# A change to a kernel

A Trainium2 kernel in raw Bass. Each change is traced through the code before it is run; then its result is given, and at the end why.

## The inputs

From the reference program:

~~~python
kernel_name = 'mk_decoder_postln_d2_seqx_r4_8d17c4'
~~~

The reference program's inputs, by name, type and shape:

~~~text
x: float32 [8, 256, 256]
ctx_768: float32 [8, 256, 192]
mask_BxS_bf1: bool [8, 256]
mask_BxS2_bf1: bool [8, 256]
L0_attn_in_proj_w: float32 [1024, 256]
L0_attn_conv_w: float32 [512, 1, 4]
L0_attn_conv_b: float32 [512]
L0_attn_x_proj_w: float32 [33, 512]
L0_attn_dt_proj_w: float32 [512, 1]
L0_attn_dt_proj_b: float32 [512]
L0_attn_A_log: float32 [512, 16]
L0_attn_D: float32 [512]
L0_attn_out_proj_w: float32 [256, 512]
L0_xattn_Wq: float32 [256, 512]
L0_xattn_Wk: float32 [192, 512]
L0_xattn_Wv: float32 [192, 512]
L0_xattn_Wo: float32 [512, 256]
L0_xattn_bo: float32 [256]
L0_ffn_gate_w: float32 [16, 256]
L0_ffn_w1: float32 [16, 256, 1024]
L0_ffn_w2: float32 [16, 1024, 256]
L1_attn_ln1_scale: float32 [256]
L1_attn_ln1_bias: float32 [256]
L1_attn_wq: float32 [256, 16, 16]
L1_attn_wk: float32 [256, 16, 16]
L1_attn_wv: float32 [256, 16, 16]
L1_attn_wo: float32 [16, 16, 256]
L1_attn_ln2_scale: float32 [256]
L1_attn_ln2_bias: float32 [256]
L1_attn_w1: float32 [256, 1024]
L1_attn_b1: float32 [1024]
L1_attn_w2: float32 [1024, 256]
L1_attn_b2: float32 [256]
L1_xattn_Wq: float32 [256, 128]
L1_xattn_Wk: float32 [192, 128]
L1_xattn_Wv: float32 [192, 256]
L1_xattn_W_film_in: float32 [256, 512]
L1_xattn_b_film_in: float32 [512]
L1_xattn_W_film_out: float32 [256, 512]
L1_xattn_b_film_out: float32 [512]
L1_xattn_g_norm_in: float32 [256]
L1_xattn_b_norm_in: float32 [256]
L1_xattn_g_norm_out: float32 [256]
L1_xattn_b_norm_out: float32 [256]
L1_xattn_g_ffn: float32 [256]
L1_xattn_b_ffn: float32 [256]
L1_xattn_W1: float32 [256, 1024]
L1_xattn_b1: float32 [1024]
L1_xattn_W2: float32 [1024, 256]
L1_xattn_b2: float32 [256]
L1_xattn_log_dt: float32 [256]
L1_xattn_A_re: float32 [256, 64]
L1_xattn_A_im: float32 [256, 64]
L1_xattn_C_re: float32 [256, 64]
L1_xattn_C_im: float32 [256, 64]
L1_xattn_D_skip: float32 [256]
L1_xattn_mod_gate: float32 []
L1_ffn_w_q: float32 [256, 2048]
L1_ffn_bn_gamma: float32 [2048]
L1_ffn_bn_beta: float32 [2048]
L1_ffn_keys: float32 [8, 64, 2, 128]
L1_ffn_down_embed: float32 [4096, 256]
L1_ffn_up_embed: float32 [4096, 256]
~~~

## The kernel

This version passes the check below. Parts that the changes do not touch are left out, as marked.

~~~python
from contextlib import ExitStack, contextmanager
import numpy as np
import concourse.bass as bass
from concourse import mybir
P = 128
B, S, D = 8, 256, 256
T = B * S
NT = T // P
KD = D // P
G4 = 512
F32 = mybir.dt.float32
BF16 = mybir.dt.bfloat16
# ... lines 13 to 21 left out
        self.eng, self.sem, self.n, self.base = eng, sem, 0, 0
# ... lines 23 to 40 left out
class Stage:
# ... lines 42 to 49 left out
    def sb(self, name, shape, dt=F32):
        return self.ctx.enter_context(self.nc.sbuf_tensor(f"{self.name}_{name}", shape, dt))
    def ps(self, name, shape, dt=F32):
        return self.ctx.enter_context(self.nc.psum_tensor(f"{self.name}_{name}", shape, dt))
    def sem(self, name):
        self.semaphores.append(self.nc.alloc_semaphore(f"{self.name}_{name}"))
        return self.semaphores[-1]
# ... lines 57 to 70 left out
    def sb(self, name, shape, dt=F32):
        return self.buffers.enter_context(self.nc.sbuf_tensor(f"{self.name}_{name}", shape, dt, side="right"))
# ... lines 73 to 100 left out
def add_row(pool, x, row):
    return pool.tensor_tensor(x[:], x[:], row[:].rearrange("p (o d) -> p o d", o=1).to_broadcast([P, NT, D]), ALU.add)
def products(nc, name, jobs, loads, dve_only=False, ahead=(), beside=None):
    with Stage(nc, name) as st:
        BANKS = 8
        ring = st.ps("ring", [P, BANKS, 512])
# ... lines 107 to 154 left out
def copy_out(eng, out, product):
    if len(out.shape) == 3:
        product = product.rearrange("p (a b) -> p a b", a=out.shape[1])
    if eng.engine == mybir.EngineType.Activation:
        return eng.activation(out, product, ACT.Copy)
    return eng.tensor_copy(out, product)
def finish_norm(nc, name, X, XT, ident, residual, total=None, base=None, out=None, also=None, eps=EPS5,
# ... lines 162 to 166 left out
    with Stage(nc, name) as st:
        R = st.ps("R", [P, RB, 512])
        TP = st.ps("TP", [P, 2, 512])
# ... lines 170 to 181 left out
        with st.block() as block:
# ... lines 183 to 200 left out
            def _(v):
                ch = Chain(v, dve_chain)
                for t in range(NT + 1):
                    u = t - 1
                    if t < NT:
                        v.wait_ge(residual_ready, t + 1)
                        v.tensor_tensor(total(t), R[:, t % RB, 0:D], base(t), ALU.add).then_inc(residual_read, 1)
# ... lines 208 to 210 left out
                    if t < NT:
# ... lines 212 to 215 left out
                        if also:
                            added = ch.mark(v.tensor_tensor(also(t), also(t), total(t), ALU.add))
# ... lines 218 to 223 left out
            if affine is not None:
                @block.gpsimd
                def _(pool):
# ... lines 227 to 229 left out
                    for t in range(NT):
                        pool.wait_ge(normed, t + 1)
                        ch.link(pool.tensor_tensor(out(t), out(t), affine[:, 0, :], ALU.mult))
                        pool.tensor_tensor(out(t), out(t), affine[:, 1, :], ALU.add)
            @block.scalar
            def _(act):
                for t in range(NT + 2):
# ... lines 237 to 239 left out
                    if t >= 2 and XT is not None:
                        u = t - 2
                        act.wait_ge(turned, u + 1)
                        if scale is None:
                            act.activation(XT[:, :, u * P:(u + 1) * P], TP[:, u % 2, 0:D].rearrange("p (k n) -> p k n", k=KD),
                                           ACT.Copy).then_inc(turned_read, 1)
# ... lines 246 to 254 left out
        self.x, self.out, self.ident = x, out, ident
# ... lines 256 to 284 left out
def norm_only(nc, name, x, out, XT, ident, base=None, eps=EPS5, scale=None, bias=None, loads=None, ahead=(),
              beside=None, store=None):
    with Stage(nc, name) as st:
        TP = st.ps("TP", [P, 4, 512])
# ... lines 289 to 301 left out
        with st.block() as block:
            @block.sync
            def _(sp):
# ... lines 305 to 310 left out
                if store:
                    result, stored = store
                    tiles_out = result.rearrange("b (h p) d -> p (b h) d", p=P)
                    for g in range(NT // GT):
                        sp.wait_ge(normed_dve, (g + 1) * (GT - 1))
                        sp.wait_ge(normed_pool, g + 1)
                        tiles = slice(g * GT, (g + 1) * GT)
# ... lines 318 to 320 left out
            def _(v):
# ... lines 322 to 324 left out
                for g in range(NT // GT + 1):
                    if g < NT // GT:
                        tiles = slice(g * GT, (g + 1) * GT)
                        if base is not None:
                            ch.link(v.tensor_tensor(x[:, tiles, :], x[:, tiles, :], base[:, tiles, :], ALU.add))
# ... lines 330 to 337 left out
                    if g:
                        tiles = slice((g - 1) * GT, g * GT)
# ... lines 340 to 371 left out
            def _(act):
                if loads:
                    loads.wait(act)
                for g in range(NT // GT + 1):
                    if g < NT // GT:
                        tiles = slice(g * GT, (g + 1) * GT)
                        act.wait_ge(stats_ready, g + 1)
                        act.activation(RS[:, tiles], MV[:, tiles, 1], ACT.Sqrt, bias=ident[:, eps:eps + 1]).then_inc(std_ready, 1)
                    if g and XT is not None:
                        for t in range((g - 1) * GT, g * GT):
                            act.wait_ge(turned, t + 1)
                            tok = slice(t * P, (t + 1) * P)
                            if scale is None:
                                act.activation(XT[:, :, tok], TP[:, t % 4, 0:D].rearrange("p (k n) -> p k n", k=KD),
                                               ACT.Copy).then_inc(turned_read, 1)
                            else:
                                for k in range(KD):
                                    ins = act.activation(XT[:, k, tok], TP[:, t % 4, k * P:(k + 1) * P], ACT.Identity,
                                                         scale=scale[:, k:k + 1], bias=bias[:, k:k + 1])
                                ins.then_inc(turned_read, 1)
DI, DS, DC = 512, 16, 4
NCH = DI // P
HALF = T // 2
NPASS = NCH * 2
BF16_ONE = 0x3F80
def stage_mamba(nc, io, X, XT, ident, KF, inputs):
    with ExitStack() as outer:
        U = outer.enter_context(nc.sbuf_tensor("mamba_U", [P, NPASS, HALF], F32))
        WO = outer.enter_context(nc.sbuf_tensor("mamba_WO", [P, NCH, D], F32))
        with Stage(nc, "mamba") as st:
            DU = st.sb("DU", [P, NPASS, HALF])
            E = st.sb("E", [P, NPASS, HALF])
            BC = st.sb("BC", [96, T], BF16)
            WD = st.sb("WD", [P, NCH, P])
            WBC = st.sb("WBC", [P, NCH, 96])
            SEL = st.sb("SEL", [96, 2 * DS, P], BF16)
            CW = st.sb("CW", [P, NCH, DC])
            VEC = st.sb("VEC", [P, 4, NCH])
            AA = st.sb("AA", [P, NPASS, DS])
            DV = st.sb("DV", [P, NPASS])
            with Stage(nc, "mamba_in") as s2:
                W = s2.sb("W", [P, KD, 2 * DI])
                SIL = s2.sb("SIL", [P, 2, G4])
                CV = s2.sb("CV", [P, 2, G4])
                R1 = s2.sb("R1", [96, 2, G4])
                MID = s2.sb("MID", [96, G4], BF16)
                UP = s2.ps("UP", [P, 2, G4])
                ZP = s2.ps("ZP", [P, 2, G4])
                PP = s2.ps("PP", [P, G4])
                DP = s2.ps("DP", [P, G4])
# ... lines 422 to 433 left out
                NG = T // G4
                def group(buf, c, g):
                    return buf[:, 2 * c + g // 2, (g % 2) * G4:(g % 2 + 1) * G4]
                with s2.block() as block:
                    @block.sync
                    def _(sp):
# ... lines 440 to 443 left out
                        sp.dma_start(SEL[:].bitcast(mybir.dt.uint16), io["sel_bc"]).then_inc(loaded, 16)
# ... lines 445 to 453 left out
                    def _(pe):
                        pe.wait_ge(w_loaded, 16)
                        def project(g):
                            if g == 0:
                                pe.wait_ge(loaded, NLOAD)
                            pe.wait_ge(gated, (g + 1) * NCH)
                            if g:
                                pe.wait_ge(bc_read, g)
                                pe.wait_ge(exp_ready, g * NCH)
                            for dst, w, m in ((PP, WBC, 96), (DP, WD, P)):
                                for c in range(NCH):
                                    ins = pe.matmul(dst[0:m, :], w[:, c, :], group(U, c, g), start=(c == 0), stop=(c == NCH - 1))
                            ins.then_inc(proj_ready, 1)
                        for g in range(NG):
                            for c in range(NCH):
                                if c == 2 and g:
                                    project(g - 1)
                                n = g * NCH + c
# ... lines 472 to 474 left out
                                for dst, col in ((UP, c * P), (ZP, DI + c * P)):
                                    for k in range(KD):
                                        ins = pe.matmul(dst[:, n % 2, :], W[:, k, col:col + P], XT[:, k, g * G4:(g + 1) * G4],
# ... lines 478 to 481 left out
                    def _(act):
                        act.wait_ge(loaded, NLOAD)
                        act.activation(AA[:], AA[:], ACT.Exp).then_inc(a_exp, 1)
                        def steps(g):
                            act.wait_ge(proj_ready, g + 1)
                            for c in range(NCH):
                                act.activation(group(E, c, g), DP[:], ACT.Exp, scale=VEC[:, 1, c:c + 1],
                                               bias=VEC[:, 2, c:c + 1]).then_inc(exp_ready, 1)
                        for g in range(NG):
                            for c in range(NCH):
                                n = g * NCH + c
# ... lines 493 to 499 left out
                    @block.vector
                    def _(v):
                        ch = Chain(v, dve_chain)
                        v.wait_ge(loaded, NLOAD)
                        v.wait_ge(a_exp, 1)
                        ch.link(v.tensor_scalar(AA[:], AA[:], -1.0, -3e38, ALU.mult, ALU.max))
                        for h in range(2):
                            ch.link(v.tensor_copy(DV[:].rearrange("p (c h) -> p h c", h=2)[:, h], VEC[:, 3, :]))
                        def split_rows(g):
                            v.wait_ge(gated, (g + 1) * NCH)
                            v.wait_ge(proj_ready, g + 1)
                            bc = BC[:, g * G4:(g + 1) * G4]
                            ch.link(v.tensor_copy(bc, PP[0:96, :]))
                            ch.link(v.tensor_tensor(R1[:, 0, :], PP[0:96, :], bc, ALU.subtract))
                            v.sem_inc(bc_read, 1)
                            ch.link(v.tensor_copy(MID[:], R1[:, 0, :]))
                            ch.link(v.tensor_tensor(R1[:, 1, :], R1[:, 0, :], MID[:], ALU.subtract))
                            ch.link(v.tensor_copy(bc[32:64], MID[32:64, :]))
                            ch.link(v.tensor_copy(bc[64:96], R1[64:96, 1, :]))
                            for c in range(NCH):
                                v.wait_ge(exp_ready, g * NCH + c + 1)
                                ch.link(v.scalar_tensor_tensor(group(DU, c, g), group(E, c, g), 1.0, group(U, c, g), ALU.add, ALU.mult))
                        for g in range(NG):
                            for c in range(NCH):
                                n = g * NCH + c
                                v.wait_ge(uz_ready, n + 1)
                                cv = CV[:, n % 2, :]
                                ch.link(v.tensor_scalar(cv, UP[:, n % 2, :], CW[:, c, DC - 1:DC], VEC[:, 0, c:c + 1], ALU.mult, ALU.add))
                                for s in range(1, DC):
                                    o = cv.rearrange("p (b t) -> p b t", t=S)[:, :, s:]
                                    i = UP[:, n % 2, :].rearrange("p (b t) -> p b t", t=S)[:, :, 0:S - s]
                                    ch.link(v.scalar_tensor_tensor(o, i, CW[:, c, DC - 1 - s:DC - s], o, ALU.mult, ALU.add))
                                v.sem_inc(u_read, 1)
                                v.wait_ge(silu_ready, n + 1)
                                v.tensor_tensor(group(U, c, g), cv, SIL[:, n % 2, :], ALU.mult).then_inc(gated, 1)
                            if g:
                                split_rows(g - 1)
                        split_rows(NG - 1)
# ... lines 538 to 649 stand in the diff
            h, col = t // (NT // 2), (t % (NT // 2)) * P
            for c in range(NCH):
                ins = pe.matmul(out, U[:, 2 * c + h, col:col + P], WO[:, c, :], start=(c == 0), stop=(c == NCH - 1))
            return ins
        finish_norm(nc, "mamba_norm", X, XT, ident, out_product)
    return next_inputs
NHEAD, DH = 8, 64
INNER = NHEAD * DH
NIN = INNER // P
DCTX = 192
KC = [P, DCTX - P]
def load_context(io, CT):
    return [(CT[0:KC[k], k, :], io["ctxT"][k * P:k * P + KC[k], :]) for k in range(2)]
def load_split(W, src):
    return [(W[0:KC[k], k, :], src[k * P:k * P + KC[k], :]) for k in range(2)]
def xattn_inputs(nc, io):
    x = Inputs(nc, "xattn")
    x.CT = x.sb("CT", [P, 2, T])
    x.WQ = x.sb("WQ", [P, KD, INNER])
    x.WK = x.sb("WK", [P, 2, INNER])
    x.WV = x.sb("WV", [P, 2, INNER])
    x.pairs = load_context(io, x.CT) + load_split(x.WK, io["L0_xattn_Wk"]) + load_split(x.WV, io["L0_xattn_Wv"]) + [
        (x.WQ[:], io["L0_xattn_Wq"].rearrange("(k p) n -> p k n", p=P))]
    return x.ready()
def stage_xattn(nc, io, X, XT, ident, KF, inputs):
    with Stage(nc, "xa") as st:
        QT = st.sb("QT", [P, NIN, T])
        WO = st.sb("WO", [P, NIN, D])
        BO = st.sb("BO", [P, D])
        with Stage(nc, "xb") as s1:
            KT = s1.sb("KT", [P, NIN, T])
            V = s1.sb("V", [P, NT, INNER])
            CT, WQ, WK, WV = inputs.CT, inputs.WQ, inputs.WK, inputs.WV
            jobs = []
            for g in range(T // G4):
                tok = slice(g * G4, (g + 1) * G4)
                for c in range(NIN):
                    col = slice(c * P, (c + 1) * P)
                    jobs.append((QT[:, c, tok], [(WQ[:, k, col], XT[:, k, tok]) for k in range(KD)], copy_out))
                    jobs.append((KT[:, c, tok], [(WK[0:KC[k], k, col], CT[0:KC[k], k, tok]) for k in range(2)], copy_out))
# ... lines 690 to 692 left out
            products(nc, "xproj", jobs, inputs.loads, ahead=[out_loads])
            inputs.free()
# ... lines 695 to 700 left out
def attention(nc, ident, QT, KT, V, X, BO, out_loads):
    NU = B * NIN
    SCALE = float(DH) ** -0.5
    with Stage(nc, "attn") as st:
# ... lines 705 to 709 left out
        SC = st.ps("SC", [P, 2, 4, S])
        TP = st.ps("TP", [P, 2, 2, S])
        OT = st.ps("OT", [P, 2, 512])
# ... lines 713 to 723 left out
        with st.block() as block:
            @block.tensor
            def _(pe):
                def scores(m):
# ... lines 728 to 730 left out
                    for t in range(2):
                        for h in range(2):
                            r = slice(h * DH, (h + 1) * DH)
# ... lines 734 to 765 left out
            def _(act):
# ... lines 767 to 774 left out
                def out_copy(m):
                    act.wait_ge(out_ready, m + 1)
                    b, c = m // NIN, m % NIN
                    act.activation(QT[:, c, b * S:(b + 1) * S], OT[:, m % 2, 0:S], ACT.Copy).then_inc(out_copied, 1)
                exps(0)
                for m in range(NU):
# ... lines 781 to 785 left out
                    act.activation(PT[:, m % 2, 0], TP[:, 0], ACT.Copy).then_inc(turned_act, 1)
# ... lines 787 to 790 left out
            def _(pool):
                out_loads.wait(pool)
                add_row(pool, X, BO)
                for m in range(NU):
# ... lines 795 to 797 left out
                    pool.tensor_tensor(PN[:, m % 2], PR[:, m % 2], SM[:, m, :].rearrange("p (j o) -> p j o", o=1).to_broadcast([P, 4, S]),
# ... lines 799 to 821 left out
NE, HID = 16, 1024
CAP = int(1.25 * T / NE)
SLOTS = NE * CAP
HC_ = CAP // 2
# ... lines 826 to 833 left out
class S4dTables:
# ... lines 835 to 888 left out
    def exponents(self, v):
# ... lines 890 to 896 left out
        W = self.W
        v.tensor_scalar(W[:, 1, :], self.AI[:], 0.25, None, ALU.add)
        v.tensor_copy(W[:, 2, :], self.AI[:])
        ch.link(v.tensor_scalar(W[:, 3, :], self.AI[:], 0.5, None, ALU.mult))
        ch.link(v.tensor_scalar(W[:, 4:7, :], W[:, 1:4, :], MAGIC, None, ALU.add))
# ... lines 902 to 908 left out
    def factor_step(self, v, n):
        ch = self.small
        th, s1, s2, s3, t4, t5, er, ei, nr, ni, a2, t11 = (self.W[:, i, :] for i in range(12))
        Ar, Ai, Cr, Ci = (self.PAR[:, i, :] for i in range(1, 5))
        if n == 0:
            v.wait_ge(self.tanh_ready, 1)
            v.wait_ge(self.small_sines, 1)
            ch.link(v.tensor_scalar(t4, th, -1.0, 1.0, ALU.mult, ALU.add))
            ch.link(v.reciprocal(t4, t4))
            v.tensor_tensor(s3, s3, s3, ALU.mult)
            ch.link(v.scalar_tensor_tensor(t5, th, 2.0, t4, ALU.mult, ALU.mult))
            ch.link(v.tensor_tensor(er, t5, s1, ALU.mult))
            v.scalar_tensor_tensor(ei, t5, 1.0, s2, ALU.add, ALU.mult)
            ch.link(v.scalar_tensor_tensor(er, s3, -2.0, er, ALU.mult, ALU.add))
        elif n == 1:
            self.combine(v, nr, Cr, er, Ci, ei, ALU.subtract)
            self.combine(v, ni, Cr, ei, Ci, er, ALU.add)
            self.combine(v, a2, Ar, Ar, Ai, Ai, ALU.add)
        elif n == 2:
            ch.link(v.reciprocal(a2, a2))
            self.combine(v, er, nr, Ar, ni, Ai, ALU.add)
# ... lines 930 to 932 left out
    def gpsimd_program(self, pool):
        ch = Chain(pool, self.pool_chain)
        def wide(x):
            return x.rearrange("p (d o) -> p d o", o=1).to_broadcast([P, D, LO])
        for n, x in enumerate((self.UU, self.U2, self.VV)):
            pool.wait_ge(self.phases_ready, n + 1)
            ch.link(pool.tensor_scalar(self.TT[:], x[:], MAGIC, None, ALU.add))
# ... lines 940 to 950 left out
        pool.tensor_tensor(self.UU[:], self.UU[:], self.U2[:], ALU.add)
class Combine:
    BANKS = 4
    DB = 512 // LO
    def __init__(self, nc, st, io, tables, answers, FROM, WT, GA, KF):
# ... lines 956 to 959 left out
        self.KP = st.ps("KP", [P, self.BANKS, 512])
# ... lines 961 to 970 left out
    def add_answers(self, v, x, g):
        v.wait_ge(self.gathered[g], 16 * GT)
        for t in range(g * GT, (g + 1) * GT):
            ins = v.scalar_tensor_tensor(x[:, t, :], self.GA[:, t, :], self.WT[:, t:t + 1], x[:, t, :], ALU.mult, ALU.add)
# ... lines 975 to 980 left out
    def kernel_products(self, pe):
        for d in range(D):
            n, i = divmod(d, self.DB)
# ... lines 984 to 1005 left out
def stage_moe(nc, io, X, XT, ident, KF, inputs):
# ... lines 1007 to 1024 left out
def moe_route(nc, io, X, XT, ident, TO, FROM, WT, dispatch, first_loads):
    with Stage(nc, "route") as st:
# ... lines 1027 to 1042 left out
        LG = st.ps("LG", [P, NT, NE])
        CS = st.ps("CS", [P, NT, NE])
        loaded = st.sem("loaded")
        zero_ready = st.sem("zero_ready")
        zeroed = st.sem("zeroed")
# ... lines 1048 to 1055 left out
        with st.block() as block:
            @block.sync
            def _(sp):
# ... lines 1059 to 1063 left out
                sp.dma_start(dispatch[0:SLOTS, :].rearrange("(p r) d -> p (r d)", p=P), ZERO[:]).then_inc(zeroed, 16)
                first_loads.issue(sp)
            @block.tensor
            def _(pe):
# ... lines 1068 to 1073 left out
                for t in range(NT):
                    if t:
                        pe.matmul(CS[:, t, :], TRI[:, 1, :], RUN[:, 0, t, :], start=True, stop=False)
                    ins = pe.matmul(CS[:, t, :], TRI[:, 0, :], OH[:, t, :], start=(t == 0), stop=True)
# ... lines 1078 to 1085 left out
            def _(v):
# ... lines 1087 to 1098 left out
                ch.link(v.tensor_tensor(OH[:], EI[:].rearrange("p (o e) -> p o e", o=1).to_broadcast([P, NT, NE]),
                                        FI[:].rearrange("p (t o) -> p t o", o=1).to_broadcast([P, NT, NE]), ALU.is_equal))
# ... lines 1101 to 1103 left out
                for i in range(4):
                    d, old, new = 2 ** i, i % 2, (i + 1) % 2
                    v.tensor_copy(RUN[:, new, 1:1 + d, :], RUN[:, old, 1:1 + d, :])
                    ch.link(v.tensor_tensor(RUN[:, new, 1 + d:, :], RUN[:, old, 1 + d:, :], RUN[:, old, 1:NT - d, :], ALU.add))
                v.sem_inc(onehot_ready, 1)
                v.wait_ge(counted, 1)
                ch.link(v.tensor_tensor(OH[:], OH[:], CS[:], ALU.mult))
                ch.link(v.tensor_reduce(LOC[:], OH[:], AX_X, ALU.add))
                ch.link(v.tensor_scalar(LOC[:], LOC[:], 1.0, None, ALU.subtract))
                ch.link(v.tensor_scalar(KEEP[:], LOC[:], float(CAP), None, ALU.is_lt))
                ch.link(v.scalar_tensor_tensor(FI[:], FI[:], float(CAP), LOC[:], ALU.mult, ALU.add))
# ... lines 1115 to 1118 left out
                ch.link(v.tensor_tensor(FI[:], FI[:], TI[:], ALU.add))
# ... lines 1120 to 1124 left out
            def _(pool):
                pool.wait_ge(routed, 1)
                pool.wait_ge(zeroed, 16)
# ... lines 1128 to 1131 left out
def moe_experts(nc, io, ident, dispatch, answers, tables, W1, W2, first_loads):
    with Stage(nc, "experts") as st:
# ... lines 1134 to 1138 left out
        TP = st.ps("TP", [P, 512])
        HP = st.ps("HP", [P, 4, 512])
        YT = st.ps("YT", [P, 2, 512])
        YP = st.ps("YP", [HC_, 2, D])
# ... lines 1143 to 1154 left out
        with st.block() as block:
# ... lines 1156 to 1175 left out
            def _(pe):
# ... lines 1177 to 1185 left out
                def turn_back(e):
# ... lines 1187 to 1189 left out
                    for a in range(2):
                        for k in range(KD):
                            ins = pe.transpose(YP[:, a, k * P:(k + 1) * P], YS[:, e % 2, k, a * HC_:(a + 1) * HC_], ident[:, 0:P])
# ... lines 1193 to 1227 left out
            def _(act):
                tables.scalar_step(act, 0)
                for e in range(NE):
# ... lines 1231 to 1239 left out
                    act.activation(YS[:, e % 2].rearrange("p k n -> p (k n)"), YT[:, e % 2, 0:KD * CAP], ACT.Copy).then_inc(ys_copied, 1)
                    tables.scalar_step(act, e + 1)
            @block.vector
            def _(v):
# ... lines 1244 to 1248 left out
                def answers_out(e):
# ... lines 1250 to 1252 left out
                    v.tensor_copy(YE[:, e % 2], YP[:]).then_inc(y_copied, 1)
# ... lines 1254 to 1277 left out
def phi_out(v, out, product):
    return v.tensor_scalar(out, product, 0.0, PHI_EPS, ALU.max, ALU.add)
def mlp(nc, name, XT, W1, B1, HT, func, loads, base, B2, ahead):
    with Stage(nc, name) as st:
        ring = st.ps("ring", [P, 8, G4])
        ready = st.sem("ready")
        read = st.sem("read")
        steps = [(g, c) for g in range(T // G4) for c in range(NHID)]
        with st.block() as block:
            @block.tensor
            def _(pe):
                loads.wait(pe)
                for n, (g, c) in enumerate(steps):
                    if n >= 8:
                        pe.wait_ge(read, n - 7)
                    for k in range(KD):
                        ins = pe.matmul(ring[:, n % 8, :], W1[:, k, c * P:(c + 1) * P], XT[:, k, g * G4:(g + 1) * G4],
# ... lines 1295 to 1304 left out
            def _(act):
                loads.wait(act)
                for n, (g, c) in enumerate(steps):
                    act.wait_ge(ready, n + 1)
                    act.activation(HT[:, c, g * G4:(g + 1) * G4], ring[:, n % 8, :], func, bias=B1[:, 0, c:c + 1]).then_inc(read, 1)
# ... lines 1310 to 1315 left out
def stage_performer(nc, io, X, XT, ident, KF, inputs):
    with Stage(nc, "pf") as st:
# ... lines 1318 to 1326 left out
        with Stage(nc, "pg") as s1:
# ... lines 1328 to 1346 left out
            for g in range(T // G4):
                tok = slice(g * G4, (g + 1) * G4)
                for W, OUT in ((WQ, QT), (WK, KT)):
                    for c in range(LC):
                        jobs.append((OUT[:, c, tok], [(W[:, k, c * P:(c + 1) * P], XT[:, k, tok]) for k in range(KD)], phi_out))
# ... lines 1352 to 1372 left out
def turn_tiles(nc, name, Y, YT, ident):
    with Stage(nc, name) as st:
        TP = st.ps("TP", [P, 4, 512])
        turned = st.sem("turned")
        read = st.sem("read")
        with st.block() as block:
# ... lines 1379 to 1387 left out
            def _(act):
                for t in range(NT):
                    act.wait_ge(turned, t + 1)
                    act.activation(YT[:, :, t * P:(t + 1) * P], TP[:, t % 4, 0:D].rearrange("p (k n) -> p k n", k=KD), ACT.Copy).then_inc(read, 1)
def performer_core(nc, ident, QT, KT, VA, MASK, AO):
    NU = B * LC
    with Stage(nc, "pfcore") as st:
# ... lines 1395 to 1397 left out
        SC = st.ps("SC", [P, LHC, 512])
        OP = st.ps("OP", [P, 2, 512])
        TP = st.ps("TP", [P, 2, 512])
# ... lines 1401 to 1407 left out
        with st.block() as block:
            @block.tensor
            def _(pe):
# ... lines 1411 to 1417 left out
                def outs(m):
# ... lines 1419 to 1422 left out
                    for h in range(LHC):
                        hd = c * LHC + h
                        r = slice(h * LPAD, (h + 1) * LPAD)
# ... lines 1426 to 1428 left out
                for m in range(NU):
# ... lines 1430 to 1432 left out
                    for h in range(LHC):
                        r = slice(h * LPAD, h * LPAD + LD)
# ... lines 1435 to 1447 left out
            def _(act):
                for m in range(NU):
# ... lines 1450 to 1452 left out
                    act.activation(OS[:, m % 2, :], OP[:, m % 2, 0:S], ACT.Copy).then_inc(out_copied, 1)
            @block.vector
            def _(v):
                ch = Chain(v, dve_chain)
                def norm(m):
# ... lines 1458 to 1461 left out
                    for a in range(2):
                        ch.link(v.tensor_tensor(AO[:, 2 * b + a, c * LHC * LD:(c + 1) * LHC * LD].rearrange("p (h d) -> p h d", h=LHC),
                                                tp[:, a, :, 0:LD], RD[:, a, :].rearrange("p (h o) -> p h o", o=1).to_broadcast([P, LHC, LD]),
                                                ALU.mult))
                    v.sem_inc(normed, 1)
                for m in range(NU):
# ... lines 1468 to 1472 left out
                    tri = MASK[:, 0:1, :].to_broadcast([P, LHC, P])
# ... lines 1474 to 1483 left out
def stage_s4d(nc, io, X, XT, ident, KF, inputs):
    with Stage(nc, "s4") as st:
# ... lines 1486 to 1491 left out
        with Stage(nc, "s5") as s1:
            CTT = s1.sb("CTT", [P, KD, T])
            topk_attention(nc, io, X, XT, ident, CTT, Z, FO, conv_loads, inputs)
# ... lines 1495 to 1524 left out
def topk_attention(nc, io, X, XT, ident, CTT, Z, FO, conv_loads, inputs):
    with Stage(nc, "tk") as st:
# ... lines 1527 to 1540 left out
        CT, WQ, WK, WV, M8 = inputs.CT, inputs.WQ, inputs.WK, inputs.WV, inputs.M8
        with Stage(nc, "tl") as s2:
            jobs = []
            for g in range(T // G4):
                tok = slice(g * G4, (g + 1) * G4)
                jobs.append((QT[:, tok], [(WQ[:, k, :], XT[:, k, tok]) for k in range(KD)], copy_out))
                jobs.append((KT[:, tok], [(WK[0:KC[k], k, :], CT[0:KC[k], k, tok]) for k in range(2)], copy_out))
            for t in range(NT):
                jobs.append((V[:, t, :], [(CT[0:KC[k], k, t * P:(t + 1) * P], WV[0:KC[k], k, :]) for k in range(2)], copy_out))
            products(nc, "tkproj", jobs, inputs.loads, ahead=[film_loads], beside=NormBeside(nc, s2, X, Z, ident))
# ... lines 1551 to 1585 left out
        with st.block() as block:
# ... lines 1587 to 1637 left out
            def _(pool):
# ... lines 1639 to 1641 left out
                def mask(n):
                    pool.wait_ge(scores_read, n + 1)
                    b = n // 2
                    pool.tensor_tensor(SS[:, n % 2], SS[:, n % 2], MB[:, b * S:(b + 1) * S].rearrange("p (o q) -> p o q", o=1).to_broadcast([P, XH, S]),
                                       ALU.add).then_inc(masked, 1)
                def film(n):
# ... lines 1648 to 1651 left out
                    pool.tensor_tensor(Z[:, n, :], Z[:, n, :], FI[:, n % 2, D:2 * D], ALU.add).then_inc(updated, 1)
# ... lines 1653 to 1658 left out
            def _(act):
                def film(n):
# ... lines 1661 to 1665 left out
                    act.activation(FO[:, n, :], FP[:, 1, :], ACT.Copy, scale=GATE[:]).then_inc(film_read, 1)
                def scale(n):
# ... lines 1668 to 1671 left out
                    act.activation(SS[:, n % 2], SC[:, :, 0:S], ACT.Copy, scale=float(XD) ** -0.5).then_inc(scores_read, 1)
                film_loads.wait(act)
                scale(0)
                for n in range(NT):
# ... lines 1676 to 1688 left out
                    act.activation(AT[:, n % 2], TP[:, n % 2, 0, :].rearrange("p (k q) -> p k q", k=2), ACT.Copy).then_inc(turned_read, 1)
# ... lines 1690 to 1692 left out
            def _(v):
                ch = Chain(v, dve_chain)
                def pooled_out(n):
                    v.wait_ge(pooled, n + 1)
                    tok = slice(n * P, (n + 1) * P)
                    v.tensor_tensor(CTT[:, :, tok], TP[:, n % 2, 1, :].rearrange("p (c q) -> p c q", c=KD),
                                    TM[:, tok].rearrange("p (o q) -> p o q", o=1).to_broadcast([P, KD, P]), ALU.mult).then_inc(pooled_read, 1)
# ... lines 1700 to 1732 left out
def s4d_convolve(nc, DFT, INV, SK, KF, X, Z, FO, loads):
    NP = B // 2
    with Stage(nc, "cv") as st:
# ... lines 1736 to 1739 left out
        YP = st.ps("YP", [P, 2, 2, D])
# ... lines 1741 to 1746 left out
        y_read = st.sem("y_read")
# ... lines 1748 to 1750 left out
        with st.block() as block:
# ... lines 1752 to 1754 left out
            def _(pe):
# ... lines 1756 to 1765 left out
                for pr in range(NP):
# ... lines 1767 to 1769 left out
                    for h in range(2):
                        if pr:
                            pe.wait_ge(y_read, 2 * (pr - 1) + h + 1)
# ... lines 1773 to 1776 left out
            def _(pool):
                ch = Chain(pool, pool_chain)
                loads.wait(pool)
                for pr in range(NP):
                    if pr >= 2:
                        pool.wait_ge(y_ready, 2 * (pr - 1))
                    for ft in range(2):
                        pool.wait_ge(prod_ready, 2 * pr + ft + 1)
                        ch.link(pool.tensor_tensor(YF[:, pr % 2, 2 * ft], MM[:, 0], MM[:, 1], ALU.subtract))
                        pool.tensor_tensor(YF[:, pr % 2, 2 * ft + 1], MM[:, 2], MM[:, 3], ALU.add).then_inc(prod_used, 1)
                    if pr:
                        pool.wait_ge(y_read, 2 * pr)
# ... lines 1789 to 1791 left out
            def _(v):
# ... lines 1793 to 1806 left out
                for pr in range(NP):
# ... lines 1808 to 1810 left out
                    for h in range(2):
# ... lines 1812 to 1816 left out
                        v.sem_inc(y_read, 1)
# ... lines 1818 to 1820 left out
PH, PK, NK = 8, 8, 64
# ... lines 1822 to 1825 left out
UNIT = 32
# ... lines 1827 to 1845 left out
def peer_sides(nc, XT, ident, SV, IV, expert_loads, inputs):
    with Stage(nc, "sides") as st:
# ... lines 1848 to 1865 left out
        with st.block() as block:
# ... lines 1867 to 1870 left out
            def _(pe):
# ... lines 1872 to 1879 left out
                inputs.loads.wait(pe)
# ... lines 1881 to 1902 left out
            def _(v):
# ... lines 1904 to 1915 left out
                inputs.loads.wait(v)
# ... lines 1917 to 1934 left out
def peer_experts(nc, io, X, XT, ident, SV, IV, DOWN, UP, expert_loads):
    NB = T // BLK
    UB = BLK // UNIT
    NU = NB * UB
    NP = J2 // 2
    PU = NP // UB
    TB = BLK // P
    N = TB * PH
    TURN_AT, EXP_AT = 5, 2
    RING = NP + 2
# ... lines 1945 to 1948 left out
    with Stage(nc, "ex") as st:
# ... lines 1950 to 1956 left out
        AB = st.sb("AB", [P, 3, N * PK], U32)
# ... lines 1958 to 1984 left out
        with st.block() as block:
# ... lines 1986 to 2045 left out
            def _(act):
                for b in range(NB):
                    for q in range(NP):
# ... lines 2049 to 2056 left out
                        if q == TURN_AT * PU + PU - 1:
                            n = turn_place(b, 0)
                            act.wait_ge(hidden, n + 1)
                            act.activation(KEYS[:, b % 2, 0:2, :], HP[:, n % 2], ACT.Copy).then_inc(hidden_read, 1)
                            act.wait_ge(hidden, n + 2)
                            act.activation(KEYS[:, b % 2, 2, :], HP[:, (n + 1) % 2, 0, :], ACT.Copy).then_inc(hidden_read, 1)
            @block.gpsimd
            def _(pool):
                for b in range(NB):
                    if b:
                        pool.wait_ge(hits_read, b)
                    for a in range(TB):
# ... lines 2069 to 2071 left out
                        pool.tensor_tensor(AS[:, a], sx, sy, ALU.add).then_inc(summed, 1)
# ... lines 2073 to 2080 left out
            def _(v):
                ch = Chain(v, dve_chain)
                def answer_out(v, m):
                    v.wait_ge(out_ready, m + 1)
                    v.tensor_tensor(X[:, m, :], X[:, m, :], OP[:, m % 2, 0:D], ALU.add).then_inc(out_read, 1)
                def sides(n):
                    b, tok = n // UB, slice(n % UB * UNIT, (n % UB + 1) * UNIT)
# ... lines 2088 to 2097 left out
                def pick(b, a):
# ... lines 2099 to 2106 left out
                    if a == TB - 1:
                        v.tensor_tensor(PR[:], TV[:], TV[:, :, 0:1].to_broadcast([P, N, PK]), ALU.subtract).then_inc(picked, 1)
# ... lines 2109 to 2149 left out
                for n in range(NU):
# ... lines 2151 to 2154 left out
                    v.wait_ge(hidden_read, (b + 1) * RING)
# ... lines 2156 to 2163 left out
FIRST_INPUTS = {stage_xattn: xattn_inputs, stage_s4d: topk_inputs, stage_peer: sides_inputs}
# ... lines 2165 to 2170 left out
def build(nc, io, out, stages=None):
    with nc.sbuf_tensor("X", [P, NT, D], F32) as X, nc.sbuf_tensor("XT", [P, KD, T], F32) as XT, \
            nc.sbuf_tensor("ident", [P, NI], F32) as ident, ExitStack() as until_peer:
        KF = until_peer.enter_context(nc.sbuf_tensor("KF", [P, NF, D], F32))
        stored = nc.alloc_semaphore("stored")
        stages = STAGES if stages is None else stages
        stage_load(nc, io, X, XT, ident, with_x=stage_mamba not in stages)
        inputs = None
        for stage in stages:
            if stage is stage_peer:
                until_peer.close()
            if inputs is None and stage in FIRST_INPUTS:
                inputs = FIRST_INPUTS[stage](nc, io)
                issue_inputs(nc, inputs)
            inputs = stage(nc, io, X, XT, ident, KF, inputs)
# ... lines 2186 to 2275 left out
~~~

## The check

Each version is built for the chip and then run in the instruction-level simulator with its race detector on. The run must end, and the outputs must be finite and agree with the reference within bounds. A version can fail by a data race, a semaphore race, a deadlock, NaN or inf, wrong values, a read of memory that it has not written, or a refusal by the build. The simulator fills memory that was never written with NaN and refuses most reads of bytes that still belong to an earlier tile.

## Change 1, to the kernel above

~~~diff
--- before.py
+++ after.py
@@ -538,112 +538,140 @@
             next_inputs = xattn_inputs(nc, io)
             with Stage(nc, "scan") as s3:
                 NROW = (T // G4) * DS
-                N = NROW * NCH
-                RING = 3
-                AB = s3.sb("AB", [P, 2, G4])
-                BU = s3.sb("BU", [P, RING, G4])
-                H = s3.sb("H", [P, RING, G4])
+                NPAIR = NROW * 2
+                RING = 4
+                FROM_POOL = NCH - 1
+                H = s3.sb("H", [P, RING, 2, G4])
                 CS = s3.sb("CS", [P, 2, G4])
-                HC = s3.sb("HC", [P, RING, G4])
+                BS = s3.sb("BS", [P, 2, G4])
+                BU = XT[:].rearrange("p k t -> p (k t)").rearrange("p (r c t) -> p r c t", r=2, c=NCH)
+                AB = s3.ps("AB", [P, 2, G4])
                 YP = s3.ps("YP", [P, NCH, G4])
-                BP = s3.ps("BP", [P, 2, G4])
-                CP = s3.ps("CP", [P, 2, G4])
+                BP = s3.ps("BP", [P, G4])
+                CP = s3.ps("CP", [P, G4])
                 zeroed = s3.sem("zeroed")
                 b_ready = s3.sem("b_ready")
                 c_ready = s3.sem("c_ready")
+                b_copied = s3.sem("b_copied")
+                c_copied = s3.sem("c_copied")
                 decay_ready = s3.sem("decay_ready")
-                c_copied = s3.sem("c_copied")
-                bu_ready = s3.sem("bu_ready")
+                bu_dve = s3.sem("bu_dve")
+                bu_pool = s3.sem("bu_pool")
                 h_ready = s3.sem("h_ready")
                 hc_ready = s3.sem("hc_ready")
                 y_added = s3.sem("y_added")
                 y_read = s3.sem("y_read")
-                def at(n):
-                    r, c = divmod(n, NCH)
-                    return r, r // DS, r % DS, c
-                def tokens(buf, c, g):
-                    return buf[:, 2 * c + g // 2, (g % 2) * G4:(g % 2 + 1) * G4]
+                def tokens(buf, cs, g):
+                    return buf[:].rearrange("p (c q) t -> p c q t", q=2)[:, cs, g // 2, (g % 2) * G4:(g % 2 + 1) * G4]
                 def later(x):
                     return x.rearrange("p (b t) -> p b t", t=S)[:, :, 1:]
+                def over(x, n):
+                    return x.rearrange("p (o t) -> p o t", o=1).to_broadcast([P, n, G4])
                 with s3.block() as block:
                     @block.sync
                     def _(sp):
                         next_inputs.loads.issue(sp)
                     @block.gpsimd
                     def _(pool):
-                        pool.memset(AB[:], 0.0).then_inc(zeroed, 1)
-                        for n in range(N):
-                            r, g, s, c = at(n)
-                            pool.wait_ge(h_ready, n + 1)
-                            if c == 0:
-                                pool.wait_ge(c_copied, r + 1)
-                            if n >= RING:
-                                pool.wait_ge(y_added, n - RING + 1)
-                            pool.tensor_tensor(HC[:, n % RING, :], H[:, n % RING, :], CS[:, r % 2, :], ALU.mult).then_inc(hc_ready, 1)
+                        def last_input(r):
+                            pool.wait_ge(b_copied, r + 1)
+                            if r >= 2:
+                                pool.wait_ge(h_ready, NCH * (r - 1))
+                            pool.tensor_tensor(BU[:, r % 2, FROM_POOL], tokens(DU, FROM_POOL, r // DS), BS[:, r % 2], ALU.mult).then_inc(bu_pool, 1)
+                        last_input(0)
+                        for m in range(NPAIR):
+                            r = m // 2
+                            pool.wait_ge(h_ready, 2 * (m + 1))
+                            pool.wait_ge(c_copied, r + 1)
+                            pool.tensor_tensor(H[:, m % RING], H[:, m % RING], over(CS[:, r % 2], 2), ALU.mult).then_inc(hc_ready, 1)
+                            if m % 2 == 0 and r + 1 < NROW:
+                                last_input(r + 1)
                     @block.tensor
                     def _(pe):
                         def spread(r):
                             g, s = divmod(r, DS)
-                            if r >= 2:
-                                pe.wait_ge(bu_ready, NCH * (r - 1))
                             tok = slice(g * G4, (g + 1) * G4)
-                            pe.matmul(BP[:, r % 2, :], SEL[:, s, :], BC[:, tok], start=True, stop=True).then_inc(b_ready, 1)
-                            if r >= 2:
-                                pe.wait_ge(c_copied, r - 1)
-                            pe.matmul(CP[:, r % 2, :], SEL[:, DS + s, :], BC[:, tok], start=True, stop=True).then_inc(c_ready, 1)
-                        spread(0)
-                        spread(1)
-                        for n in range(N):
-                            r, g, s, c = at(n)
-                            if c == NCH - 1 and r + 2 < NROW:
-                                spread(r + 2)
-                            pe.wait_ge(hc_ready, n + 1)
-                            if g and s == 0:
-                                pe.wait_ge(y_read, (g - 1) * NCH + c + 1)
-                            pe.matmul(YP[:, c, :], ident[:, 0:P], HC[:, n % RING, :], start=(s == 0), stop=(s == DS - 1)).then_inc(y_added, 1)
+                            if r:
+                                pe.wait_ge(bu_dve, 2 * r)
+                                pe.wait_ge(b_copied, r)
+                            pe.matmul(BP[:], SEL[:, s, :], BC[:, tok], start=True, stop=True).then_inc(b_ready, 1)
+                            if r:
+                                pe.wait_ge(c_copied, r)
+                            pe.matmul(CP[:], SEL[:, DS + s, :], BC[:, tok], start=True, stop=True).then_inc(c_ready, 1)
+                        for r in range(3):
+                            spread(r)
+                        for m in range(NPAIR):
+                            r = m // 2
+                            g, s = divmod(r, DS)
+                            pe.wait_ge(hc_ready, m + 1)
+                            for i in range(2):
+                                c = 2 * (m % 2) + i
+                                if g and s == 0:
+                                    pe.wait_ge(y_read, (g - 1) * NCH + c + 1)
+                                ins = pe.matmul(YP[:, c, :], ident[:, 0:P], H[:, m % RING, i], start=(s == 0), stop=(s == DS - 1))
+                            ins.then_inc(y_added, 1)
+                            if m % 2 == 1 and r + 3 < NROW:
+                                spread(r + 3)
                     @block.scalar
                     def _(act):
                         def copy_c(r):
                             act.wait_ge(c_ready, r + 1)
                             if r >= 2:
-                                act.wait_ge(hc_ready, NCH * (r - 1))
-                            act.activation(CS[:, r % 2, :], CP[:, r % 2, :], ACT.Copy).then_inc(c_copied, 1)
+                                act.wait_ge(hc_ready, 2 * (r - 1))
+                            act.activation(CS[:, r % 2, :], CP[:], ACT.Copy).then_inc(c_copied, 1)
+                        def copy_b(r):
+                            act.wait_ge(b_ready, r + 1)
+                            if r >= 2:
+                                act.wait_ge(bu_pool, r - 1)
+                            act.activation(BS[:, r % 2, :], BP[:], ACT.Copy).then_inc(b_copied, 1)
+                        copy_b(0)
+                        copy_c(0)
                         act.wait_ge(zeroed, 1)
-                        copy_c(0)
-                        for n in range(N):
-                            r, g, s, c = at(n)
+                        for n in range(NROW * NCH):
+                            r, c = divmod(n, NCH)
+                            g, s = divmod(r, DS)
                             if n >= 2:
                                 act.wait_ge(h_ready, n - 1)
                             act.activation(later(AB[:, n % 2, :]), later(tokens(E, c, g)), ACT.Exp, scale=AA[:, 2 * c, s:s + 1],
                                            bias=AA[:, 2 * c, s:s + 1]).then_inc(decay_ready, 1)
-                            if c == NCH - 2 and r + 1 < NROW:
+                            if c == 1 and r + 1 < NROW:
+                                copy_b(r + 1)
+                            if c == 2 and r + 1 < NROW:
                                 copy_c(r + 1)
                     @block.vector
                     def _(v):
-                        def inputs(n):
-                            r, g, s, c = at(n)
-                            if c == 0:
-                                v.wait_ge(b_ready, r + 1)
-                            if n >= RING:
-                                v.wait_ge(h_ready, n - RING + 1)
-                            v.tensor_tensor(BU[:, n % RING, :], tokens(DU, c, g), BP[:, r % 2, :], ALU.mult).then_inc(bu_ready, 1)
+                        def inputs(r, half):
+                            g = r // DS
+                            cs = slice(0, 2) if half == 0 else slice(2, FROM_POOL)
+                            v.wait_ge(b_ready, r + 1)
+                            if r >= 2:
+                                v.wait_ge(h_ready, NCH * (r - 1))
+                            v.tensor_tensor(BU[:, r % 2, cs], tokens(DU, cs, g), over(BP[:], cs.stop - cs.start), ALU.mult).then_inc(bu_dve, 1)
                         def y_out(g, c):
-                            v.wait_ge(y_added, ((g + 1) * DS - 1) * NCH + c + 1)
+                            v.wait_ge(y_added, 2 * ((g + 1) * DS - 1) + c // 2 + 1)
                             u = tokens(U, c, g)
                             v.scalar_tensor_tensor(u, u, DV[:, 2 * c:2 * c + 1], YP[:, c, :], ALU.mult, ALU.add).then_inc(y_read, 1)
-                        inputs(0)
-                        for n in range(N):
-                            r, g, s, c = at(n)
-                            if n + 1 < N:
-                                inputs(n + 1)
-                            v.wait_ge(bu_ready, n + 1)
-                            v.wait_ge(decay_ready, n + 1)
-                            if n >= RING:
-                                v.wait_ge(hc_ready, n - RING + 1)
-                            v.tensor_tensor_scan(H[:, n % RING, :], AB[:, n % 2, :], BU[:, n % RING, :], 0.0, ALU.mult, ALU.add).then_inc(h_ready, 1)
-                            k = n - g * DS * NCH - 1
-                            if g and 0 <= k < NCH:
-                                y_out(g - 1, k)
+                        v.memset(AB[:], 0.0).then_inc(zeroed, 1)
+                        for half in range(2):
+                            inputs(0, half)
+                        for m in range(NPAIR):
+                            r, half = divmod(m, 2)
+                            g, s = divmod(r, DS)
+                            if r + 1 < NROW:
+                                inputs(r + 1, half)
+                            if m >= RING:
+                                v.wait_ge(y_added, m - RING + 1)
+                            for i in range(2):
+                                c, n = 2 * half + i, 2 * m + i
+                                if c == FROM_POOL:
+                                    v.wait_ge(bu_pool, r + 1)
+                                else:
+                                    v.wait_ge(bu_dve, 2 * r + half + 1)
+                                v.wait_ge(decay_ready, n + 1)
+                                v.tensor_tensor_scan(H[:, m % RING, i], AB[:, n % 2, :], BU[:, r % 2, c], 0.0, ALU.mult, ALU.add).then_inc(h_ready, 1)
+                            if g and s < 2 and m % (2 * DS) in (1, 2):
+                                for c in range(2 * (m % (2 * DS) - 1), 2 * (m % (2 * DS))):
+                                    y_out(g - 1, c)
                         for c in range(NCH):
                             y_out(T // G4 - 1, c)
         def out_product(pe, t, out):
~~~

### Trace

1. Hunks, in order.
 - Constants: N becomes NPAIR = 2·NROW, RING 3→4, FROM_POOL = 3.
 - Buffers: H is [P,4,2,512]. HC and the SBUF AB and BU are gone. BS is new. BU becomes a view of XT.
 - PSUM: AB moves in with 2 banks, YP has 4, BP and CP have 1 each.
 - Semaphores: b_copied, bu_dve and bu_pool are new; bu_ready is gone.
 - Helpers: `tokens` takes a chunk or slice; `over` broadcasts.
 - gpsimd: makes chunk 3 of BU and multiplies H by CS in place, per pair.
 - tensor: three spreads ahead, two matmuls per y_added.
 - scalar: copy_b is added, and exp writes PSUM.
 - vector: memsets AB, makes chunks 0-2 of BU, scans in pairs, y_out regrouped.

2. Space. PSUM is 2+4+1+1 = 8 banks, exactly the eight that exist. UP, ZP, PP and DP belong to `mamba_in`, which closes before `scan`. In SBUF the old scan buffers took 4+6+6+4+6 = 26 KiB; the new ones take 16+4+4 = 24 KiB. XT holds 2·2048 = 4096 floats per partition, and the view needs 2·4·512 = 4096. The last printed reads of XT are the `mamba_in` matmuls in the previous block. `finish_norm` writes XT again afterwards.

3. Shapes. `tokens(DU, slice(0,2), g)` is [P,2,512] against `over(BP[:], 2)`. Half 1 gives slice(2,3) and `over(...,1)`, both [P,1,512]. `tokens(DU,3,g)`, BS[:, r%2] and BU[:, r%2, 3] are [P,512]. With q=2, index (c, g//2) is the old 2c+g//2. All agree.

4. Engine rules. gpsimd touches BU, DU, BS, H and CS, all SBUF; its old memset of AB has moved to vector, as PSUM requires. The scan has one PSUM input (AB), since BU is in SBUF. Writes into AB are fp32. The `inputs` call also has only BP in PSUM.

5. AB. The memset increments zeroed; scalar waits for it before exp 0. Exp n waits h_ready n-1, so scan n-2 is done with slot n%2. The scan waits decay_ready n+1, which also carries zeroed, so column 0 of each batch is visible. Scalar writes one bank while vector reads the other. Exp never touches the zero columns, because of `later`.

6. BU slots. inputs(2, half) waits h_ready 4: scans 0..3 of r=0 have read slot 0. last_input(2) waits the same. The scan for c=0,1 waits bu_dve 2r+1, c=2 waits 2r+2, and c=3 waits bu_pool r+1. Three chunks by vector and one by gpsimd cover all four. The same-engine write-then-scan is closed by the bu_dve wait.

7. BS and CS. copy_b(2) waits bu_pool 1, so last_input(0) has read BS slot 0. copy_c(2) waits hc_ready 2, so pairs 0 and 1 have read CS slot 0. At r=63 these are bu_pool 62 and hc_ready 124, matching last_input(61) and pairs 122,123.

8. H. Scan pair 4 waits y_added 1: tensor has read pair 0, which itself followed hc_ready 1. gpsimd waits h_ready 2(m+1), both halves of the pair. y_added is on the second matmul only; the Trainium skill's TensorE page states that MATMULs complete in program order, so the first is covered. In-place gpsimd multiply: each core stays on its own partitions and the input and output are the same elements.

9. BP and CP rewrites. spread(r) waits bu_dve 2r, b_copied r and c_copied r. For r=3 that is inputs(2,1), copy_b(2) and copy_c(2) complete. Both readers of BP are waited for.

10. Can the start deadlock? spread(0) gives b_ready 1, c_ready 1 (count-1 values for CP too). Scalar runs copy_b(0), copy_c(0); vector runs inputs(0,0), inputs(0,1), so bu_dve 2. spread(1) runs. Vector m=0: inputs(1,0), scans 0 and 1. Scalar: exp 0, exp 1, copy_b(1), exp 2, copy_c(1). gpsimd: last_input(0), pair 0, last_input(1). Vector m=1: inputs(1,1) makes bu_dve 4, releasing spread(2). m=2 needs b_ready 3, now met. m=4 needs b_ready 4 from spread(3), issued after tensor pair 1, which needs hc_ready 2 and so h_ready 4, met at m=1; spread(3) needs bu_dve 6 from m=3. It advances.

11. Middle, g=1: m=32 needs y_added 29. Tensor pair 32 waits y_read 1. Vector m=33 needs b_ready 18 for inputs(17,1), from spread(17) after pair 29, and y_added 30, from pair 29. It then runs y_out(0,0) and y_out(0,1), waiting 2·15+0+1 = 31, pair 30. m=34 needs b_ready 19, from spread(18) after pair 31, and y_added 31. It does y_out 2,3 waiting 32. Tensor pair 33 waits y_read 3 then 4. No cycle. Last: y_out waits 127 and 128, and NPAIR = 128. Spread stops at r=63.

12. YP. Chunk c closes at s=15 and reopens with start=True only after its y_read. Each chunk has its own bank, so no start flag disturbs another.

13. Semaphore races? Each new semaphore is raised by one engine: b_copied by scalar, bu_dve by vector, bu_pool by gpsimd. The counts are monotone.

14. BP now has two readers, `act.activation(BS..., BP[:])` and vector `inputs(r, half)`. Are they ordered? copy_b(r) waits b_ready and bu_pool r-1, and exp 4r-3 before it waits h_ready 4r-4. That does not order it after inputs(r,0). inputs(r,·) has no wait on b_copied. The two reads may overlap in one bank. The Trainium skill's PSUM page says two reads by ScalarE and VectorE in one bank and quadrant collide on the chip. This place is open for silicon. As data dependence there is no write between them, and every write is ordered by step 9, so values in a simulator stay right; only a checker that counts read pairs as bank conflicts would object. The printed code does not settle that.

15. Arithmetic: BS is an fp32 copy of BP, the products and sums are the same, and H·CS feeds the same identity matmul. Values should hold.

16. Weighing: slots, counts and the start all close. The riskiest access as data is the in-place H ring, closed by `v.wait_ge(y_added, m - RING + 1)`. The residual risk is the unordered pair of reads of BP. With no write involved, the forecast leans to a pass, with a bank conflict as the alternative.

Verdict before the run: it passes the check (chance of passing: 66 in 100).

### Result

The version failed with a data race.

~~~text
PsumBankConflict: PSUM bank conflict (core 0): Activation READ(scan_BP) and the earlier DVE READ(scan_BP) both use PSUM bank 6, partitions 0-31, and nothing orders them: the earlier instruction is DVE instruction #126 and engine Activation is only synchronized with DVE instructions through #123.
Prior Instruction I-2811 : DVE TensorTensor wait:S[scan_b_ready]>=1 out=[dt.float32@XT_set+1024:[[4096, 128], [1, 512]]] in=[dt.float32@mamba_DU_set+4096:[[8192, 128], [1, 512]], dt.float32@scan_BP_set:[[512, 128], [1, 512]]] op=AluOpType.mult  update:S[scan_bu_dve]++1
Current Instruction I-1915 : ACT Activation wait:S[scan_b_ready]>=1 out=[dt.float32@scan_BS_set:[[1024, 128], [1, 512]]] in=[dt.float32@scan_BP_set:[[512, 128], [1, 512]], 0, 1, 0] func=ActivationFunctionType.Copy  update:S[scan_b_copied]++1
~~~

## Trying a fix

Step 14 found it: the message's Activation read is `copy_b(0)`, and DVE #126, writing `XT_set+1024`, is `inputs(0, 1)`. Both wait only for `scan_b_ready` at 1 and read bank 6. Repair: make every `inputs` read wait for that row's `b_copied`; no other scan bank has two readers.

~~~diff
--- before.py
+++ after.py
@@ -644,5 +644,5 @@
                             g = r // DS
                             cs = slice(0, 2) if half == 0 else slice(2, FROM_POOL)
-                            v.wait_ge(b_ready, r + 1)
+                            v.wait_ge(b_copied, r + 1)
                             if r >= 2:
                                 v.wait_ge(h_ready, NCH * (r - 1))
~~~

`b_copied` at r + 1 puts both vector reads after `copy_b(r)` and, through it, after the matmul. The next `copy_b` follows `spread(r + 1)`, which waits for `bu_dve` at 2r + 2, so the reverse pair is ordered too. The new risk is a cycle: `copy_b(r + 1)` follows exp 4r + 1, which needs `h_ready` 4r, and those scans precede `inputs(r + 1, 0)`. A hidden second fault remains possible, but the other banks' counts close. Chance of passing: 89 in 100.

The patched version passed the check.

The run confirms that one wait ends the conflict and that no deadlock follows; the patched version was not run on a chip. The fault is cured: one order of the two reads was needed. Given up is an overlap: vector's first product for row r now also waits behind scalar's exp 4r-3, which precedes `copy_b(r)` from r = 1 on. `pe.wait_ge(b_copied, r)` is now redundant but harmless.

## Why change 1 failed

The deciding rule is in the message: two engines' accesses to one PSUM bank and partition quadrant must be ordered, reads included. The Trainium skill's page on PSUM says the same, and reports `PSUM_COLLISION`, status 1004 and mostly wrong data for overlapping ScalarE and VectorE reads (this kernel not run on a chip). Before the change only vector read BP; scalar read CP, in other banks.

The trace in hindsight. Step 14 had the fault in hand: "inputs(r,·) has no wait on b_copied", with both reads possible at once in one bank. It even cited the page that makes this a collision. It then assumed that the race detector might ignore a pair with no write and said "The printed code does not settle that". The result reports this PSUM bank conflict as a data race, and the page's rule includes reads against reads.

Step 16 leaned to a pass on the same assumption, although it named the unordered pair as the residual risk.

Step 9 shows that writes to BP follow both readers; it says nothing of the readers against each other. Its numbers hold, as do the counts in steps 7, 10 and 11. The remark "count-1 values for CP too" in step 10 has no clear meaning. The patched version passed, so the check found no second fault.

To carry over. When a change adds a second engine that reads the same quadrant of a PSUM bank, look for a wait, or a chain of waits through other engines, between the two readers as well as between each reader and the next writer. An unordered ScalarE and VectorE read of one bank and quadrant is a fault even with no write in the pair.
